# A change to a kernel

A Trainium2 kernel in raw Bass. Each change is traced through the code before it is run; then its result is given, and at the end why.

## The inputs

From the reference program:

~~~python
kernel_name = 'mk_hybrid_d1_jaxref_r4_895a68'
~~~

The reference program's inputs, by name, type and shape:

~~~text
L0_attn_a_x: float32 [2, 2048, 256]
L0_attn_a_wq: float32 [256, 256]
L0_attn_a_wk: float32 [256, 256]
L0_attn_a_wv: float32 [256, 256]
L0_attn_a_wo: float32 [256, 256]
L0_attn_b_Wqk: float32 [256, 512]
L0_attn_b_bqk: float32 [512]
L0_attn_b_Wgate: float32 [256, 16]
L0_attn_b_bgate: float32 [16]
L0_attn_b_Wproj: float32 [256, 256]
L0_attn_b_bproj: float32 [256]
L0_ffn_gate_w: float32 [8, 256]
L0_ffn_w1: float32 [8, 256, 256]
L0_ffn_w2: float32 [8, 256, 256]
~~~

## The kernel

This version passes the check below. Parts that the changes do not touch are left out, as marked.

~~~python
import concourse.bass as bass
from concourse import mybir
from contextlib import ExitStack
fp32 = mybir.dt.float32
fp16 = mybir.dt.float16
bf16 = mybir.dt.bfloat16
i32 = mybir.dt.int32
u32 = mybir.dt.uint32
ALU = mybir.AluOpType
ACT = mybir.ActivationFunctionType
AX = mybir.AxisListType
P = 128
B, S, D = 2, 2048, 256
N = B * S
TILES = N // P
SEQ_TILES = S // P
C = D // P
H = 16
HD = D // H
E = 8
F = 256
FC = F // P
CAP = N // E
EPS_LN = 1e-5
EPS_DEN = 1e-6
BIG = 1e30
ROW = D + E
WINDOWS = [max(4, 256 // 2 ** h) for h in range(H)]
REACH = [min(P, w) for w in WINDOWS]
REACH_AT = [sum(REACH[:h]) for h in range(H)]
REACH_ALL = sum(REACH)
WS = 16.0
ROUNDS = 14
ROUNDS_UNROLLED = 7
GROUPS = P // E
GT = N // GROUPS
SLOT_HI, SLOT_LO = 32, CAP // 32
PLACED = 66
def later(t, n):
    return not isinstance(t, int) or t >= n
def active(t):
    return not isinstance(t, int) or 0 <= t < TILES
def pipeline(eng, slot, first, lo, hi, last, unroll, ring):
    assert (hi - lo) % unroll == 0 and unroll % ring == 0
    for i in range(first, lo):
        slot(i, i % ring)
    with eng.Fori(0, (hi - lo) // unroll) as n:
        for u in range(unroll):
            slot(n * unroll + (lo + u), (lo + u) % ring)
    for i in range(hi, last + 1):
        slot(i, i % ring)
def head(g, j):
    return 8 * (g // 2) + 2 * j + g % 2
# ... lines 54 to 61 left out
TIED = [tied(0), tied(1)]
TIED_AT = [0, TIED[0][1]]
TIED_ALL = TIED[0][1] + TIED[1][1]
class Core:
    def __init__(self, nc, ctx):
# ... lines 67 to 74 left out
        self.eps = self.sb("eps", [P, 1], fp32)
        self.wg = self.sb("wg", [P, C, E], fp32)
        self.wg16 = self.sb("wg16", [P, 2, C, E], fp16)
        self.mask_q = self.sb("mask_q", [P, 4, 4, P], bf16)
        self.mask_k = self.sb("mask_k", [P, 4, 4, P], bf16)
        self.tied_q = self.sb("tied_q", [P, TIED_ALL], bf16)
        self.tied_k = self.sb("tied_k", [P, TIED_ALL], bf16)
    def sb(self, name, shape, dt):
        return self.ctx.enter_context(self.nc.sbuf_tensor(name, shape, dt))
    def ps(self, name):
        return self.ctx.enter_context(self.nc.psum_tensor(name, [P, 512], fp32))
def setup(nc, k, gate_wt):
    with ExitStack() as ctx:
        zeroed = nc.alloc_semaphore("zeroed")
        ready = nc.alloc_semaphore("ident_ready")
        copied = nc.alloc_semaphore("ident_copied")
        loaded = nc.alloc_semaphore("wg_loaded")
        with nc.Block() as block:
            @block.sync
            def _(sp):
                sp.dma_start(k.wg[:, :, :], gate_wt.rearrange("(c p) e -> p c e", p=P)).then_inc(loaded, 16)
                sp.wait_ge(loaded, 16)
            @block.gpsimd
            def _(pool):
                pool.memset(k.ident[:, :], 0.0).then_inc(zeroed, 1)
                pool.memset(k.half[:, :], -0.5).then_inc(zeroed, 1)
                pool.memset(k.eps[:, :], EPS_LN).then_inc(zeroed, 1)
                pool.wait_ge(zeroed, 3)
                pool.affine_select(out=k.ident[:, :], in_=k.ident[:, :], compare_op=ALU.not_equal, fill=1.0,
                                   base=0, pattern=[[-1, P]], channel_multiplier=1).then_inc(ready, 1)
            @block.vector
            def _(dve):
                dve.wait_ge(ready, 1)
                dve.tensor_copy(k.ident16[:, :], k.ident[:, :]).then_inc(copied, 1)
                dve.tensor_copy(k.identb[:, :], k.ident[:, :]).then_inc(copied, 1)
                dve.wait_ge(loaded, 16)
                dve.tensor_scalar(k.wg16[:, 0, :, :], k.wg[:, :, :], WS, None, ALU.mult).then_inc(copied, 1)
                dve.wait_ge(copied, 3)
                dve.scalar_tensor_tensor(k.wg16[:, 1, :, :], k.wg[:, :, :], WS, k.wg16[:, 0, :, :], ALU.mult,
                                         ALU.subtract).then_inc(copied, 1)
                dve.wait_ge(copied, 4)
def split_product(pe, out, x, w, all_terms=False):
    terms = [(n, m, c) for n, m in ((0, 0), (0, 1), (1, 0), (1, 1))[:4 if all_terms else 3] for c in range(C)]
    for n, m, c in terms:
        last = pe.matmul(out, x[:, n, c, :], w[:, m, c, :], start=((n, m, c) == terms[0]), stop=((n, m, c) == terms[-1]))
    return last
# ... lines 121 to 147 left out
def linear_attention(nc, k, x_in, wq, wk, wv, wo, x_base, rows):
    with ExitStack() as ctx:
        def sb(name, shape, dt=fp32):
            return ctx.enter_context(nc.sbuf_tensor("la_" + name, shape, dt))
        def sem(name):
            return nc.alloc_semaphore("la_" + name)
        w = sb("w", [P, C, 3 * D])
        w_o = sb("wo", [P, C, D])
        w16 = sb("w16", [P, 2, C, 3 * D], fp16)
        w_o16 = sb("wo16", [P, 2, C, D], fp16)
# ... lines 158 to 168 left out
        v1 = sb("v1", [P, 2, H, 2 * HD])
        qk = sb("qk", [P, 2, 2 * D])
        stack = sb("stack", [P, 2, 2, H, 4, HD], fp16)
        qS = sb("qS", [P, 2, H // 2, P], fp16)
        kS = sb("kS", [P, 2, H // 2, P], fp16)
# ... lines 174 to 183 left out
        (w_loaded, consts, cfill, dfill, x_first, x_loaded) = (sem(n) for n in (
            "w_loaded", "consts", "cfill", "dfill", "x_first", "x_loaded"))
        (stats_d, mv_d, veps_d, rstd_d, xn_d, xT_p, xT_d, qk_p, v_p, ex_d, relu_d, v_d, feat_d, hi_d, lo_d,
         qS_p, kS_p, qT_p, qS_d, kS_d, qT_d, sc_p, sc_d, out_p, outT_d, o2_p, den_d, rden_d, o_d,
         oT_p, oT_d, y_p, x1_d, kv_p, kvm_d, state_d, stats2_d, mv2_d, veps2_d, rstd2_d, xn2_d,
         x2T_p, x2T_d, lg_p, lg_d, x1_s, xn2_s, st_p, w_hi, w_lo, xlo_d, olo_d, x2lo_d) = (sem(n) for n in (
            "stats_d", "mv_d", "veps_d", "rstd_d", "xn_d", "xT_p", "xT_d", "qk_p", "v_p", "ex_d", "relu_d",
            "v_d", "feat_d", "hi_d", "lo_d", "qS_p", "kS_p", "qT_p", "qS_d", "kS_d", "qT_d", "sc_p", "sc_d",
            "out_p", "outT_d", "o2_p", "den_d", "rden_d", "o_d", "oT_p", "oT_d", "y_p", "x1_d", "kv_p",
            "kvm_d", "state_d", "stats2_d", "mv2_d", "veps2_d", "rstd2_d", "xn2_d", "x2T_p", "x2T_d",
            "lg_p", "lg_d", "x1_s", "xn2_s", "st_p", "w_hi", "w_lo",
            "xlo_d", "olo_d", "x2lo_d"))
        X, QK, V, TQ, TK, S0, S1, O = k.bank
        SC = [S0, S1]
        XCHUNK = 4
        with nc.Block() as block:
            @block.sync
            def _(sp):
                x_view = x_in.rearrange("(t p) d -> p t d", p=P)
                for g in range(TILES // XCHUNK):
                    sp.dma_start(k.x[:, g * XCHUNK:(g + 1) * XCHUNK, :],
                                 x_view[:, g * XCHUNK:(g + 1) * XCHUNK, :]).then_inc(x_first if g == 0 else x_loaded, 16)
                    if g == 0:
                        for n, wx in enumerate((wq, wk, wv)):
                            sp.dma_start(w[:, :, n * D:(n + 1) * D],
                                         wx.rearrange("(c p) n -> p c n", p=P)).then_inc(w_loaded, 16)
                        sp.dma_start(w_o[:, :, :], wo.rearrange("(c p) n -> p c n", p=P)).then_inc(w_loaded, 16)
                def slot(i, p):
                    t, q = i - 1, (p + 1) % 2
                    if active(t):
                        sp.wait_ge(x1_d, t + 1)
                        sp.dma_start(x_base[bass.ds(t * P, P), :], x1[:, q, :]).then_inc(x1_s, 16)
                        sp.wait_ge(xn2_d, t + 1)
                        sp.dma_start(rows[bass.ds(t * P, P), 0:D], xn2[:, q, :]).then_inc(xn2_s, 16)
                pipeline(sp, slot, 1, 5, 29, 32, 4, 2)
                sp.wait_ge(w_loaded, 64)
                sp.wait_ge(x1_s, 16 * TILES)
                sp.wait_ge(xn2_s, 16 * TILES)
            @block.gpsimd
            def _(pool):
# ... lines 224 to 238 left out
                def slot(i, p):
                    t, q = i + 3, (p + 1) % 2
                    if active(t):
                        pool.wait_ge(mv_d, t + 1)
                        pool.tensor_tensor(veps[:, q, 0:1], mv[:, q, 1:2], k.eps[:, :], ALU.add).then_inc(veps_d, 1)
                        pool.wait_ge(veps_d, t + 1)
                        pool.tensor_tensor(rstd[:, q, 0:1], veps[:, q, 0:1], k.half[:, :], ALU.pow).then_inc(rstd_d, 1)
                    t, q = i - 1, (p + 1) % 2
                    if active(t):
                        pool.wait_ge(mv2_d, t + 1)
                        pool.tensor_tensor(veps2[:, q, 0:1], mv2[:, q, 1:2], k.eps[:, :], ALU.add).then_inc(veps2_d, 1)
                        pool.wait_ge(veps2_d, t + 1)
                        pool.tensor_tensor(rstd2[:, q, 0:1], veps2[:, q, 0:1], k.half[:, :], ALU.pow).then_inc(rstd2_d, 1)
                pipeline(pool, slot, -3, 5, 29, 32, 4, 2)
            @block.vector
            def _(dve):
                dve.memset(state[:, :, :, :], 0.0).then_inc(dfill, 1)
                dve.memset(keep[:, :], 1.0).then_inc(dfill, 1)
                dve.memset(v1[:, :, :, :], 1.0).then_inc(dfill, 1)
                dve.memset(stack[:, :, :, :, :, :], 0.0).then_inc(dfill, 1)
                dve.wait_ge(dfill, 4)
                dve.memset(keep[:, SEQ_TILES - 1:SEQ_TILES], 0.0).then_inc(consts, 1)
                dve.wait_ge(consts, 2)
                dve.wait_ge(w_hi, 2)
                dve.scalar_tensor_tensor(w16[:, 1, :, :], w[:, :, :], WS, w16[:, 0, :, :], ALU.mult,
                                         ALU.subtract).then_inc(w_lo, 1)
                dve.scalar_tensor_tensor(w_o16[:, 1, :, :], w_o[:, :, :], WS, w_o16[:, 0, :, :], ALU.mult,
                                         ALU.subtract).then_inc(w_lo, 1)
                def slot(i, p):
                    t, q = i + 3, (p + 1) % 2
                    if active(t):
                        dve.wait_ge(x_first, 16)
                        if later(t, XCHUNK):
                            dve.wait_ge(x_loaded, 16 * (TILES // XCHUNK - 1))
                        dve.bn_stats(stats[:, q, 0:6], k.x[:, bass.ds(t, 1), :].squeeze(1)).then_inc(stats_d, 1)
                        dve.wait_ge(stats_d, t + 1)
                    t, q = i - 2, p
# ... lines 276 to 391 left out
                        dve.wait_ge(out_p, t)
                    dve.tensor_tensor(sc[:, g, :, :], SC[g % 2][:, :].rearrange("p (h t) -> p h t", t=P),
                                      causal[:, :].unsqueeze(1).broadcast_to([P, 4, P]), ALU.mult).then_inc(sc_d, 1)
                pipeline(dve, slot, -3, 5, 29, 33, 4, 2)
            @block.scalar
            def _(act):
                act.wait_ge(w_loaded, 64)
                act.activation(w16[:, 0, :, :], w[:, :, :], ACT.Copy, scale=WS).then_inc(w_hi, 1)
                act.activation(w_o16[:, 0, :, :], w_o[:, :, :], ACT.Copy, scale=WS).then_inc(w_hi, 1)
                act.wait_ge(consts, 2)
                def slot(i, p):
                    t, q = i + 1, (p + 1) % 2
                    if active(t):
# ... lines 405 to 464 left out
                pipeline(act, slot, -2, 5, 29, 33, 4, 2)
            @block.tensor
            def _(pe):
                pe.wait_ge(w_lo, 2)
                pe.wait_ge(consts, 2)
                def transpose2(bank, src, done):
                    for c in range(C):
                        last = pe.transpose(bank[:, c * P:(c + 1) * P], src[:, c * P:(c + 1) * P], k.ident[:, :])
                    last.then_inc(done, 1)
# ... lines 474 to 491 left out
                def slot(i, p):
# ... lines 493 to 600 left out
                    if active(t):
                        pe.wait_ge(x2lo_d, t + 1)
                        split_product(pe, X[:, 0:E], x2T[:, q, :, :, :], k.wg16[:, :, :, :], all_terms=True).then_inc(lg_p, 1)
                pipeline(pe, slot, -2, 5, 29, 33, 4, 2)
def router(nc, k, name, rows, lists, masks):
    THRESHOLD = 0.9
    OUTSIDE = -16.0
    FAR = float(N)
    with ExitStack() as ctx:
        def sb(n, shape, dt=fp32):
            return ctx.enter_context(nc.sbuf_tensor(f"{name}_{n}", shape, dt))
        def sem(n):
            return nc.alloc_semaphore(f"{name}_{n}")
# ... lines 614 to 654 left out
        v, fill, consts, exps_d, key_p, count_d, sum_p, place_p, onehot_d, list_p, score_s, list_s, keyt_d, placed = (
            sem(n) for n in ("v", "fill", "consts", "exps_d", "key_p", "count_d", "sum_p", "place_p", "onehot_d",
                             "list_p", "score_s", "list_s", "keyt_d", "placed"))
        shift_d, score_d, masks_d, units_d, ahead_d = (sem(n) for n in ("shift_d", "score_d", "masks_d", "units_d", "ahead_d"))
        KEY, SUM, PLACE, LIST = k.bank[0:4]
        by_tile = "p j e t -> p t j e"
        with nc.Block() as block:
            @block.gpsimd
            def _(pool):
                pool.memset(ahead[:, :, :, :], 0.0).then_inc(ahead_d, 1)
                for n in range(ROUNDS + 1):
                    for m in range(3):
                        pool.memset(units[:, n, m:m + 1], (m + 1) * 4.0 ** (1 - n)).then_inc(units_d, 1)
                pool.memset(block16[:, :], 1.0).then_inc(fill, 1)
                pool.memset(before16[:, :], 1.0).then_inc(fill, 1)
                pool.iota(token_i[:, :, :, :], pattern=[[P, 2], [0, E], [2 * P, GROUPS]], base=-(N // 2),
                          channel_multiplier=1).then_inc(fill, 1)
                pool.wait_ge(fill, 3)
                for n, m in enumerate((block16, before16)):
                    mv = m[:, :].rearrange("p (e g) -> p e g", e=E)
                    pool.affine_select(out=mv, in_=mv, compare_op=ALU.is_ge, fill=0.0, base=0,
                                       pattern=[[-GROUPS, E], [0, GROUPS]], channel_multiplier=1).then_inc(fill, 1)
                    pool.wait_ge(fill, 4 + 2 * n)
                    if n == 0:
                        pool.affine_select(out=mv, in_=mv, compare_op=ALU.is_ge, fill=0.0, base=GROUPS - 1,
                                           pattern=[[GROUPS, E], [0, GROUPS]], channel_multiplier=-1).then_inc(fill, 1)
                    else:
                        pool.affine_select(out=mv, in_=mv, compare_op=ALU.is_gt, fill=0.0, base=0,
                                           pattern=[[GROUPS, E], [1, GROUPS]], channel_multiplier=-1).then_inc(fill, 1)
                    pool.wait_ge(fill, 5 + 2 * n)
                pool.tensor_copy(token[:, :, :, :], token_i[:, :, :, :]).then_inc(consts, 1)
                if masks:
                    window_masks(k, pool, masks_d)
            @block.sync
            def _(sp):
                sp.wait_ge(score_d, 1)
                sp.dma_start(rows[:, D:ROW].rearrange("(t p) e -> p t e", p=P), score[:, :, :]).then_inc(score_s, 16)
                sp.wait_ge(placed, 1)
                sp.dma_start(lists.rearrange("e (h l) -> h e l", h=SLOT_HI),
                             listed[:, :].rearrange("h (e l) -> h e l", e=E)).then_inc(list_s, 16)
                sp.wait_ge(list_s, 16)
                sp.wait_ge(score_s, 16)
            @block.scalar
            def _(act):
                act.wait_ge(shift_d, 1)
                act.activation(exps[:, :, :], shifted[:, :, :], ACT.Exp).then_inc(exps_d, 1)
            @block.tensor
            def _(pe):
                pe.wait_ge(keyt_d, 1)
                for j in range(2):
                    last = pe.transpose(KEY[:, j * P:(j + 1) * P], key_t[:, j, :, :].rearrange("p e t -> p (e t)"), k.ident[:, :])
                last.then_inc(key_p, 1)
                pe.wait_ge(consts, 1)
                with pe.Fori(0, ROUNDS // ROUNDS_UNROLLED) as n:
                    for u in range(ROUNDS_UNROLLED):
                        pe.wait_ge(count_d, n * ROUNDS_UNROLLED + (u + 1))
                        pe.matmul(SUM[:, 0:3], block16[:, :], count[:, :], start=True, stop=True).then_inc(sum_p, 1)
                pe.wait_ge(count_d, ROUNDS + 1)
                pe.matmul(SUM[:, 0:1], block16[:, :], count[:, 0:1], start=True, stop=True).then_inc(sum_p, 1)
                for n in (2, 3):
                    pe.wait_ge(count_d, ROUNDS + n)
                    pe.matmul(SUM[:, 0:1], before16[:, :], count[:, 0:1], start=True, stop=True).then_inc(sum_p, 1)
                pe.wait_ge(v, PLACED)
                for j in range(2):
                    last = pe.transpose(PLACE[:, j * P:(j + 1) * P], place[:, j * P:(j + 1) * P], k.ident[:, :])
                last.then_inc(place_p, 1)
                pe.wait_ge(onehot_d, 1)
                for e in range(E):
                    for n in range(TILES):
                        c = (n // GROUPS) * P + e * GROUPS + n % GROUPS
                        last = pe.matmul(LIST[0:SLOT_HI, e * SLOT_LO:(e + 1) * SLOT_LO], is_hi[:, :, c], lo_token[:, :, c],
                                         start=(n == 0), stop=(n == TILES - 1))
                last.then_inc(list_p, 1)
# ... lines 728 to 825 left out
def experts(nc, k, name, rows, lists, w1t, w2t, total):
    SUB = CAP // P
    with ExitStack() as ctx:
        def sb(n, shape, dt=fp32):
            return ctx.enter_context(nc.sbuf_tensor(f"{name}_{n}", shape, dt))
        def sem(n):
            return nc.alloc_semaphore(f"{name}_{n}")
        RING = 3
        assert (E - 2) % RING == 0
        index = sb("index", [P, E, SUB], u32)
        rowsb = sb("rows", [P, RING, SUB, ROW])
# ... lines 837 to 845 left out
        XB, UB, DB = k.bank[0:2], k.bank[2:4], k.bank[4:6]
# ... lines 847 to 854 left out
            def _(sp):
                sp.dma_start(index[:, :, :], lists.rearrange("e (p s) -> p e s", p=P).bitcast(u32)).then_inc(index_l, 16)
                def body(e, q, turn):
                    if later(e, 2):
                        sp.wait_ge(down_p, (e - 1) * 2)
                    sp.dma_start(w1[:, q, :, :], w1t[bass.ds(e * D, D), :].rearrange("(c p) f -> p c f", p=P)).then_inc(w_l[q], 16)
                    sp.dma_start(w2[:, q, :, :], w2t[bass.ds(e * F, F), :].rearrange("(c p) d -> p c d", p=P)).then_inc(w_l[q], 16)
                over(sp, body)
                sp.wait_ge(scatter_s, E * SUB * 16)
            @block.gpsimd
            def _(pool):
                def gather(e):
                    for s in range(SUB):
                        pool.indirect_dma_start(
                            out=rowsb[:, e % RING, s, :], out_offset=None, in_=rows,
                            in_offset=bass.IndirectOffsetOnAxis(ap=index[:, e, s:s + 1], axis=0),
                            compute_op=ALU.bypass).then_inc(gather_l[e % RING], 16)
                def scatter(e, q):
                    pool.wait_ge(y_d, (e + 1) * 2)
                    if later(e, 1):
                        pool.wait_ge(scatter_s, e * SUB * 16)
                    for s in range(SUB):
                        pool.indirect_dma_start(
                            out=total, out_offset=bass.IndirectOffsetOnAxis(ap=index[:, e, s:s + 1], axis=0),
                            in_=y[:, q, s, :], in_offset=None,
                            compute_op=ALU.add).then_inc(scatter_s, 16)
                pool.wait_ge(index_l, 16)
                for e in range(RING):
                    gather(e)
                for e in range(E):
                    scatter(e, e % RING)
                    if e + RING < E:
                        gather(e + RING)
            @block.scalar
            def _(act):
                def body(e, q, turn):
                    for c in range(C):
                        act.wait_ge(xT_p, e * C + (c + 1))
                        if later(e, 2):
                            act.wait_ge(up_p, (e - 1) * FC)
                        act.activation(xT[:, q, c, :], XB[c][:, :], ACT.Copy).then_inc(xT_d, 1)
                    for f in range(FC):
                        act.wait_ge(up_p, e * FC + (f + 1))
                        if later(e, 2):
                            act.wait_ge(down_p, (e - 1) * 2)
                        act.activation(hid[:, q, f, :], UB[f][:, :], ACT.Gelu).then_inc(hid_d, 1)
                over(act, body)
            @block.vector
            def _(dve):
                def body(e, q, turn):
                    for half in range(2):
                        dve.wait_ge(down_p, e * 2 + (half + 1))
                        if later(e, 2):
                            dve.wait_ge(scatter_s, (e - 1) * SUB * 16)
                        for s in range(2 * half, 2 * half + 2):
                            last = dve.tensor_scalar(y[:, q, s, :], DB[half][:, (s % 2) * D:(s % 2 + 1) * D],
                                                     rowsb[:, q, s, bass.ds(D + e, 1)], None, ALU.mult)
                        last.then_inc(y_d, 1)
                over(dve, body)
# ... lines 914 to 939 left out
                                                 w2[:, q, f, :], start=(f == 0), stop=(f == FC - 1))
                        last.then_inc(down_p, 1)
                over(pe, body)
def windowed_attention(nc, k, x_in, wqk, bqk, w_gate, b_gate, w_proj, b_proj, x_base, rows):
    SCALE = float(HD) ** -0.5
    TOP = 2.0 ** 14
    with ExitStack() as ctx:
        def sb(name, shape, dt=fp32):
            return ctx.enter_context(nc.sbuf_tensor("wa_" + name, shape, dt))
        def sem(name):
            return nc.alloc_semaphore("wa_" + name)
        w = sb("w", [P, C, 2 * D])
        w_g = sb("w_g", [P, C, H])
        w_p = sb("w_p", [P, C, D])
        w16 = sb("w16", [P, 2, C, 2 * D], fp16)
        w_g16 = sb("w_g16", [P, 2, C, H], fp16)
        w_p16 = sb("w_p16", [P, 2, C, D], fp16)
        b_qk = sb("b_qk", [P, 2 * D])
        b_g = sb("b_g", [P, H])
        b_p = sb("b_p", [P, D])
        mask_q, mask_k, tied_q, tied_k = k.mask_q, k.mask_k, k.tied_q, k.tied_k
        pen = sb("pen", [P, 2, TILES])
        penalty = sb("penalty", [P, 2, 2])
# ... lines 963 to 968 left out
        v1 = sb("v1", [P, 4, H, 2 * HD])
        stack = sb("stack", [P, 2, 2, H, 4, HD], fp16)
        qS = sb("qS", [P, 2, H // 2, P], fp16)
        qM = sb("qM", [P, 2, H // 2, P], fp16)
        kS = sb("kS", [P, 4, H // 2, P], fp16)
# ... lines 974 to 985 left out
        x1 = sb("x1", [P, 2, D])
        xn2 = sb("xn2", [P, 2, D])
        x2T = sb("x2T", [P, 2, 2, C, P], fp16)
        NAMES = ("w_loaded", "x_first", "x_loaded", "fill", "dfill", "consts", "stats_d", "mv_d", "veps_d", "rstd_d", "xn_d",
                 "xT_p", "xT_d", "qk_p", "gl_p", "qk_d", "gl_d", "gm_d", "gn_d", "gex_d", "ginv_d", "v_d", "hi_d", "lo_d",
                 "qS_p", "kS_p", "qS_d", "kS_d", "m_p", "red_d", "mall_d", "mhead_d", "mneg_d", "mS_p", "mS_d", "t_p", "exp_d",
                 "out_p", "outT_d", "o2_p", "rden_d", "gate_d", "o_d", "oT_p", "oT_d", "y_p", "xb_d", "x1_d", "stats2_d",
                 "mv2_d", "veps2_d", "rstd2_d", "xn2_d", "x2T_p", "x2T_d", "lg_p", "lg_d", "x1_s", "xn2_s", "w_hi", "w_lo",
                 "xlo_d", "olo_d", "x2lo_d")
        (w_loaded, x_first, x_loaded, fill, dfill, consts, stats_d, mv_d, veps_d, rstd_d, xn_d,
         xT_p, xT_d, qk_p, gl_p, qk_d, gl_d, gm_d, gn_d, gex_d, ginv_d, v_d, hi_d, lo_d,
         qS_p, kS_p, qS_d, kS_d, m_p, red_d, mall_d, mhead_d, mneg_d, mS_p, mS_d, t_p, exp_d,
         out_p, outT_d, o2_p, rden_d, gate_d, o_d, oT_p, oT_d, y_p, xb_d, x1_d, stats2_d,
         mv2_d, veps2_d, rstd2_d, xn2_d, x2T_p, x2T_d, lg_p, lg_d, x1_s, xn2_s, w_hi, w_lo, xlo_d, olo_d, x2lo_d) = (sem(n) for n in NAMES)
        X, QK, T1, M0, M1, P0, P1, O = k.bank
        MB, PB = [M0, M1], [P0, P1]
        XCHUNK = 4
        LO, HI, LAST = 5, 29, TILES + 2
        def at_tile(t):
            return k.x[:, bass.ds(t, 1), :].squeeze(1)
        with nc.Block() as block:
            @block.sync
            def _(sp):
                x_view = x_in.rearrange("(t p) d -> p t d", p=P)
                for g in range(TILES // XCHUNK):
                    sp.dma_start(k.x[:, g * XCHUNK:(g + 1) * XCHUNK, :],
                                 x_view[:, g * XCHUNK:(g + 1) * XCHUNK, :]).then_inc(x_first if g == 0 else x_loaded, 16)
                    if g == 0:
                        sp.dma_start(w[:, :, :], wqk.rearrange("(c p) n -> p c n", p=P)).then_inc(w_loaded, 16)
                        sp.dma_start(w_g[:, :, :], w_gate.rearrange("(c p) n -> p c n", p=P)).then_inc(w_loaded, 16)
                        sp.dma_start(w_p[:, :, :], w_proj.rearrange("(c p) n -> p c n", p=P)).then_inc(w_loaded, 16)
                        for dst, src in ((b_qk, bqk), (b_g, b_gate), (b_p, b_proj)):
                            sp.dma_start(dst[:, :], src.partition_broadcast(P)).then_inc(w_loaded, 16)
                def slot(i, p):
                    t = i - 2
                    if active(t):
                        sp.wait_ge(x1_d, t + 1)
                        sp.dma_start(x_base[bass.ds(t * P, P), :], x1[:, p % 2, :]).then_inc(x1_s, 16)
                        sp.wait_ge(xn2_d, t + 1)
                        sp.dma_start(rows[bass.ds(t * P, P), 0:D], xn2[:, p % 2, :]).then_inc(xn2_s, 16)
                pipeline(sp, slot, 2, LO, HI, LAST, 4, 4)
                sp.wait_ge(w_loaded, 6 * 16)
                sp.wait_ge(x1_s, 16 * TILES)
                sp.wait_ge(xn2_s, 16 * TILES)
            @block.gpsimd
            def _(pool):
                pool.wait_ge(w_loaded, 6 * 16)
                def slot(i, p):
                    t, q = i + 2, p % 2
                    if active(t):
                        pool.wait_ge(mv_d, t + 1)
                        pool.tensor_tensor(veps[:, q, 0:1], mv[:, q, 1:2], k.eps[:, :], ALU.add).then_inc(veps_d, 1)
                        pool.wait_ge(veps_d, t + 1)
                        pool.tensor_tensor(rstd[:, q, 0:1], veps[:, q, 0:1], k.half[:, :], ALU.pow).then_inc(rstd_d, 1)
                    t, q = i, p % 2
                    if active(t):
                        pool.wait_ge(xn_d, t + 1)
                        if later(t, 2):
                            pool.wait_ge(x1_d, t - 1)
                        pool.tensor_tensor(xb[:, q, :], at_tile(t), b_p[:, :], ALU.add).then_inc(xb_d, 1)
                    t, q = i - 2, p % 2
                    if active(t):
                        pool.wait_ge(mv2_d, t + 1)
                        pool.tensor_tensor(veps2[:, q, 0:1], mv2[:, q, 1:2], k.eps[:, :], ALU.add).then_inc(veps2_d, 1)
                        pool.wait_ge(veps2_d, t + 1)
                        pool.tensor_tensor(rstd2[:, q, 0:1], veps2[:, q, 0:1], k.half[:, :], ALU.pow).then_inc(rstd2_d, 1)
                pipeline(pool, slot, -2, LO, HI, LAST, 4, 4)
            @block.vector
            def _(dve):
                dve.memset(v1[:, :, :, :], 1.0).then_inc(dfill, 1)
                dve.memset(stack[:, :, :, :, :, :], 0.0).then_inc(dfill, 1)
                dve.memset(kS[:, :, :, :], 0.0).then_inc(dfill, 1)
                dve.memset(pen[:, :, :], 0.0).then_inc(dfill, 1)
                dve.wait_ge(dfill, 4)
                dve.memset(stack[:, :, 1, :, 3, 0], TOP).then_inc(dfill, 1)
                for b in range(B):
                    dve.memset(pen[:, 0, b * SEQ_TILES:b * SEQ_TILES + 1], -BIG).then_inc(dfill, 1)
                    dve.memset(pen[:, 1, b * SEQ_TILES:b * SEQ_TILES + 2], -BIG).then_inc(dfill, 1)
                dve.wait_ge(dfill, 9)
                dve.memset(gsum[:, :, :], 0.0).then_inc(consts, 1)
                dve.wait_ge(w_loaded, 6 * 16)
                dve.wait_ge(w_hi, 3)
                for split, whole in ((w16, w), (w_g16, w_g), (w_p16, w_p)):
                    dve.scalar_tensor_tensor(split[:, 1, :, :], whole[:, :, :], WS, split[:, 0, :, :], ALU.mult,
                                             ALU.subtract).then_inc(w_lo, 1)
                def maxima(t, g):
                    dve.wait_ge(m_p, t * 6 + (g + 1))
                    bank = MB[g % 2]
                    if g < 4:
                        dve.reduce_max(mdiag[:, 4 * g:4 * g + 4], bank[:, :].rearrange("p (h s) -> p h s", s=P),
                                       AX.X).then_inc(red_d, 1)
                        return
                    strips = [s for s in TIED[g - 4][0] if s[0] < 8]
                    for h, back, n, at in strips:
                        dst = mtied[:, place_of(h):place_of(h) + 1] if back == 1 else mfar[:, 0:1]
                        dve.reduce_max(dst, bank[:, at:at + n], AX.X)
                    at = [s[3] for s in TIED[g - 4][0] if s[0] >= 8][0]
                    n = REACH[H - 1]
                    first = place_of(8 + g - 4)
                    dve.reduce_max(mtied[:, first:first + 4], bank[:, at:at + 4 * n].rearrange("p (h s) -> p h s", s=n),
                                   AX.X).then_inc(red_d, 1)
                def slot(i, p):
# ... lines 1088 to 1122 left out
                        maxima(t, 2)
                    t, q = i + 2, p % 2
                    if active(t):
                        dve.wait_ge(x_first, 16)
                        if later(t, XCHUNK):
                            dve.wait_ge(x_loaded, 16 * (TILES // XCHUNK - 1))
                        dve.bn_stats(stats[:, q, 0:6], at_tile(t)).then_inc(stats_d, 1)
                        dve.wait_ge(stats_d, t + 1)
# ... lines 1131 to 1228 left out
                pipeline(dve, slot, -2, LO, HI, LAST, 4, 4)
            @block.scalar
            def _(act):
                act.wait_ge(w_loaded, 6 * 16)
                for high, whole in ((w16, w), (w_g16, w_g), (w_p16, w_p)):
                    act.activation(high[:, 0, :, :], whole[:, :, :], ACT.Copy, scale=WS).then_inc(w_hi, 1)
                act.wait_ge(consts, 1)
                def expo(t, par, n, g):
                    act.wait_ge(t_p, t * 6 + (n + 1))
                    if n < 2:
                        width = TIED[n][1]
# ... lines 1240 to 1319 left out
                pipeline(act, slot, -1, LO, HI, LAST, 4, 4)
            @block.tensor
            def _(pe):
                pe.wait_ge(w_lo, 3)
                pe.wait_ge(consts, 1)
                def transpose2(bank, src, done):
                    for c in range(C):
                        last = pe.transpose(bank[:, c * P:(c + 1) * P], src[:, c * P:(c + 1) * P], k.ident[:, :])
                    last.then_inc(done, 1)
# ... lines 1329 to 1493 left out
def hybrid_block(nc, x, wq, wk, wv, wo, wqk, bqk, w_gate, b_gate, w_proj, b_proj, gate_wt, w1t, w2t, out):
    def scratch(name, shape, dt):
        return nc.dram_tensor(name, shape, dt, kind="Internal").ap()
    middle = scratch("middle", [N, D], fp32)
    with ExitStack() as ctx:
        k = Core(nc, ctx)
        rows, lists = scratch("rows_a", [N, ROW], fp32), scratch("lists_a", [E, CAP], i32)
        with nc.cleanup_on_exit():
            setup(nc, k, gate_wt)
            linear_attention(nc, k, x, wq, wk, wv, wo, middle, rows)
        with nc.cleanup_on_exit():
            router(nc, k, "ra", rows, lists, masks=True)
            experts(nc, k, "fa", rows, lists, w1t, w2t, middle)
        rows, lists = scratch("rows_b", [N, ROW], fp32), scratch("lists_b", [E, CAP], i32)
        with nc.cleanup_on_exit():
            windowed_attention(nc, k, middle, wqk, bqk, w_gate, b_gate, w_proj, b_proj, out, rows)
        with nc.cleanup_on_exit():
            router(nc, k, "rb", rows, lists, masks=False)
            experts(nc, k, "fb", rows, lists, w1t, w2t, out)
def kernel(**inputs):
    import numpy as np
# ... lines 1515 to 1538 left out
    for name, value in b.items():
        value = np.ascontiguousarray(value)
        arrays[f"in_{name}_dram"] = value
        args.append(nc.dram_tensor(f"in_{name}_dram", value.shape, mybir.dt.from_np(value.dtype), kind="ExternalInput").ap())
    args.append(nc.dram_tensor("out_dram", [N, D], fp32, kind="ExternalOutput").ap())
# ... lines 1544 to 1547 left out
~~~

## The check

Each version is built for the chip and then run in the instruction-level simulator with its race detector on. The run must end, and the outputs must be finite and agree with the reference within bounds. A version can fail by a data race, a semaphore race, a deadlock, NaN or inf, wrong values, a read of memory that it has not written, or a refusal by the build. The simulator fills memory that was never written with NaN and refuses most reads of bytes that still belong to an earlier tile.

## Change 1, to the kernel above

~~~diff
--- before.py
+++ after.py
@@ -75,6 +75,10 @@
         self.eps = self.sb("eps", [P, 1], fp32)
         self.wg = self.sb("wg", [P, C, E], fp32)
         self.wg16 = self.sb("wg16", [P, 2, C, E], fp16)
+        self.w, self.w16 = self.sb("w", [P, C, 2 * D], fp32), self.sb("w16", [P, 2, C, 2 * D], fp16)
+        self.w_g, self.w_g16 = self.sb("w_g", [P, C, H], fp32), self.sb("w_g16", [P, 2, C, H], fp16)
+        self.w_p, self.w_p16 = self.sb("w_p", [P, C, D], fp32), self.sb("w_p16", [P, 2, C, D], fp16)
+        self.b_qk, self.b_g, self.b_p = (self.sb(n, [P, m], fp32) for n, m in (("b_qk", 2 * D), ("b_g", H), ("b_p", D)))
         self.mask_q = self.sb("mask_q", [P, 4, 4, P], bf16)
         self.mask_k = self.sb("mask_k", [P, 4, 4, P], bf16)
         self.tied_q = self.sb("tied_q", [P, TIED_ALL], bf16)
@@ -186,13 +190,13 @@
         (stats_d, mv_d, veps_d, rstd_d, xn_d, xT_p, xT_d, qk_p, v_p, ex_d, relu_d, v_d, feat_d, hi_d, lo_d,
          qS_p, kS_p, qT_p, qS_d, kS_d, qT_d, sc_p, sc_d, out_p, outT_d, o2_p, den_d, rden_d, o_d,
          oT_p, oT_d, y_p, x1_d, kv_p, kvm_d, state_d, stats2_d, mv2_d, veps2_d, rstd2_d, xn2_d,
-         x2T_p, x2T_d, lg_p, lg_d, x1_s, xn2_s, st_p, w_hi, w_lo, xlo_d, olo_d, x2lo_d) = (sem(n) for n in (
+         x2T_p, x2T_d, lg_p, lg_d, x1_s, xn2_s, st_p, w_hi, w_lo, xlo_d, olo_d, x2lo_d, wo_loaded) = (sem(n) for n in (
             "stats_d", "mv_d", "veps_d", "rstd_d", "xn_d", "xT_p", "xT_d", "qk_p", "v_p", "ex_d", "relu_d",
             "v_d", "feat_d", "hi_d", "lo_d", "qS_p", "kS_p", "qT_p", "qS_d", "kS_d", "qT_d", "sc_p", "sc_d",
             "out_p", "outT_d", "o2_p", "den_d", "rden_d", "o_d", "oT_p", "oT_d", "y_p", "x1_d", "kv_p",
             "kvm_d", "state_d", "stats2_d", "mv2_d", "veps2_d", "rstd2_d", "xn2_d", "x2T_p", "x2T_d",
             "lg_p", "lg_d", "x1_s", "xn2_s", "st_p", "w_hi", "w_lo",
-            "xlo_d", "olo_d", "x2lo_d"))
+            "xlo_d", "olo_d", "x2lo_d", "wo_loaded"))
         X, QK, V, TQ, TK, S0, S1, O = k.bank
         SC = [S0, S1]
         XCHUNK = 4
@@ -200,14 +204,14 @@
             @block.sync
             def _(sp):
                 x_view = x_in.rearrange("(t p) d -> p t d", p=P)
-                for g in range(TILES // XCHUNK):
+                sp.dma_start(k.x[:, 0:1, :], x_view[:, 0:1, :]).then_inc(x_first, 16)
+                for n, wx in enumerate((wq, wk, wv)):
+                    sp.dma_start(w[:, :, n * D:(n + 1) * D], wx.rearrange("(c p) n -> p c n", p=P)).then_inc(w_loaded, 16)
+                sp.dma_start(k.x[:, 1:XCHUNK, :], x_view[:, 1:XCHUNK, :]).then_inc(x_first, 16)
+                sp.dma_start(w_o[:, :, :], wo.rearrange("(c p) n -> p c n", p=P)).then_inc(wo_loaded, 16)
+                for g in range(1, TILES // XCHUNK):
                     sp.dma_start(k.x[:, g * XCHUNK:(g + 1) * XCHUNK, :],
-                                 x_view[:, g * XCHUNK:(g + 1) * XCHUNK, :]).then_inc(x_first if g == 0 else x_loaded, 16)
-                    if g == 0:
-                        for n, wx in enumerate((wq, wk, wv)):
-                            sp.dma_start(w[:, :, n * D:(n + 1) * D],
-                                         wx.rearrange("(c p) n -> p c n", p=P)).then_inc(w_loaded, 16)
-                        sp.dma_start(w_o[:, :, :], wo.rearrange("(c p) n -> p c n", p=P)).then_inc(w_loaded, 16)
+                                 x_view[:, g * XCHUNK:(g + 1) * XCHUNK, :]).then_inc(x_loaded, 16)
                 def slot(i, p):
                     t, q = i - 1, (p + 1) % 2
                     if active(t):
@@ -216,7 +220,8 @@
                         sp.wait_ge(xn2_d, t + 1)
                         sp.dma_start(rows[bass.ds(t * P, P), 0:D], xn2[:, q, :]).then_inc(xn2_s, 16)
                 pipeline(sp, slot, 1, 5, 29, 32, 4, 2)
-                sp.wait_ge(w_loaded, 64)
+                sp.wait_ge(w_loaded, 48)
+                sp.wait_ge(wo_loaded, 16)
                 sp.wait_ge(x1_s, 16 * TILES)
                 sp.wait_ge(xn2_s, 16 * TILES)
             @block.gpsimd
@@ -254,20 +259,15 @@
             def _(dve):
                 dve.memset(state[:, :, :, :], 0.0).then_inc(dfill, 1)
                 dve.memset(keep[:, :], 1.0).then_inc(dfill, 1)
-                dve.memset(v1[:, :, :, :], 1.0).then_inc(dfill, 1)
-                dve.memset(stack[:, :, :, :, :, :], 0.0).then_inc(dfill, 1)
+                dve.memset(v1[:, :, :, HD:2 * HD], 1.0).then_inc(dfill, 1)
+                dve.memset(stack[:, :, :, :, 3, :].rearrange("p q n h d -> p (q n) h d"), 0.0).then_inc(dfill, 1)
                 dve.wait_ge(dfill, 4)
                 dve.memset(keep[:, SEQ_TILES - 1:SEQ_TILES], 0.0).then_inc(consts, 1)
                 dve.wait_ge(consts, 2)
-                dve.wait_ge(w_hi, 2)
-                dve.scalar_tensor_tensor(w16[:, 1, :, :], w[:, :, :], WS, w16[:, 0, :, :], ALU.mult,
-                                         ALU.subtract).then_inc(w_lo, 1)
-                dve.scalar_tensor_tensor(w_o16[:, 1, :, :], w_o[:, :, :], WS, w_o16[:, 0, :, :], ALU.mult,
-                                         ALU.subtract).then_inc(w_lo, 1)
                 def slot(i, p):
                     t, q = i + 3, (p + 1) % 2
                     if active(t):
-                        dve.wait_ge(x_first, 16)
+                        dve.wait_ge(x_first, 32 if later(t, 1) else 16)
                         if later(t, XCHUNK):
                             dve.wait_ge(x_loaded, 16 * (TILES // XCHUNK - 1))
                         dve.bn_stats(stats[:, q, 0:6], k.x[:, bass.ds(t, 1), :].squeeze(1)).then_inc(stats_d, 1)
@@ -392,11 +392,18 @@
                         dve.wait_ge(out_p, t)
                     dve.tensor_tensor(sc[:, g, :, :], SC[g % 2][:, :].rearrange("p (h t) -> p h t", t=P),
                                       causal[:, :].unsqueeze(1).broadcast_to([P, 4, P]), ALU.mult).then_inc(sc_d, 1)
-                pipeline(dve, slot, -3, 5, 29, 33, 4, 2)
+                slot(-3, 1)
+                dve.wait_ge(w_hi, 2)
+                dve.scalar_tensor_tensor(w16[:, 1, :, :], w[:, :, :], WS, w16[:, 0, :, :], ALU.mult,
+                                         ALU.subtract).then_inc(w_lo, 1)
+                dve.scalar_tensor_tensor(w_o16[:, 1, :, :], w_o[:, :, :], WS, w_o16[:, 0, :, :], ALU.mult,
+                                         ALU.subtract).then_inc(w_lo, 1)
+                pipeline(dve, slot, -2, 5, 29, 33, 4, 2)
             @block.scalar
             def _(act):
-                act.wait_ge(w_loaded, 64)
+                act.wait_ge(w_loaded, 48)
                 act.activation(w16[:, 0, :, :], w[:, :, :], ACT.Copy, scale=WS).then_inc(w_hi, 1)
+                act.wait_ge(wo_loaded, 16)
                 act.activation(w_o16[:, 0, :, :], w_o[:, :, :], ACT.Copy, scale=WS).then_inc(w_hi, 1)
                 act.wait_ge(consts, 2)
                 def slot(i, p):
@@ -465,7 +472,6 @@
                 pipeline(act, slot, -2, 5, 29, 33, 4, 2)
             @block.tensor
             def _(pe):
-                pe.wait_ge(w_lo, 2)
                 pe.wait_ge(consts, 2)
                 def transpose2(bank, src, done):
                     for c in range(C):
@@ -601,8 +607,10 @@
                     if active(t):
                         pe.wait_ge(x2lo_d, t + 1)
                         split_product(pe, X[:, 0:E], x2T[:, q, :, :, :], k.wg16[:, :, :, :], all_terms=True).then_inc(lg_p, 1)
-                pipeline(pe, slot, -2, 5, 29, 33, 4, 2)
-def router(nc, k, name, rows, lists, masks):
+                slot(-2, 0)
+                pe.wait_ge(w_lo, 2)
+                pipeline(pe, slot, -1, 5, 29, 33, 4, 2)
+def router(nc, k, name, rows, lists, window=None):
     THRESHOLD = 0.9
     OUTSIDE = -16.0
     FAR = float(N)
@@ -656,6 +664,7 @@
             sem(n) for n in ("v", "fill", "consts", "exps_d", "key_p", "count_d", "sum_p", "place_p", "onehot_d",
                              "list_p", "score_s", "list_s", "keyt_d", "placed"))
         shift_d, score_d, masks_d, units_d, ahead_d = (sem(n) for n in ("shift_d", "score_d", "masks_d", "units_d", "ahead_d"))
+        w_loaded, w_hi, w_lo = sem("w_loaded"), sem("w_hi"), sem("w_lo")
         KEY, SUM, PLACE, LIST = k.bank[0:4]
         by_tile = "p j e t -> p t j e"
         with nc.Block() as block:
@@ -683,10 +692,25 @@
                                            pattern=[[GROUPS, E], [1, GROUPS]], channel_multiplier=-1).then_inc(fill, 1)
                     pool.wait_ge(fill, 5 + 2 * n)
                 pool.tensor_copy(token[:, :, :, :], token_i[:, :, :, :]).then_inc(consts, 1)
-                if masks:
+                if window:
                     window_masks(k, pool, masks_d)
+                    pool.wait_ge(w_hi, 3)
+                    for split, whole in ((k.w16, k.w), (k.w_g16, k.w_g), (k.w_p16, k.w_p)):
+                        for c in range(C):
+                            pool.tensor_scalar(whole[:, c, :], whole[:, c, :], WS, None, ALU.mult).then_inc(w_lo, 1)
+                    pool.wait_ge(w_lo, 3 * C)
+                    for split, whole in ((k.w16, k.w), (k.w_g16, k.w_g), (k.w_p16, k.w_p)):
+                        pool.tensor_tensor(split[:, 1, :, :], whole[:, :, :], split[:, 0, :, :], ALU.subtract).then_inc(w_lo, 1)
+                    pool.wait_ge(w_lo, 3 * C + 3)
             @block.sync
             def _(sp):
+                if window:
+                    wqk, bqk, w_gate, b_gate, w_proj, b_proj = window
+                    for dst, src in ((k.w, wqk), (k.w_g, w_gate), (k.w_p, w_proj)):
+                        sp.dma_start(dst[:, :, :], src.rearrange("(c p) n -> p c n", p=P)).then_inc(w_loaded, 16)
+                    for dst, src in ((k.b_qk, bqk), (k.b_g, b_gate), (k.b_p, b_proj)):
+                        sp.dma_start(dst[:, :], src.partition_broadcast(P)).then_inc(w_loaded, 16)
+                    sp.wait_ge(w_loaded, 6 * 16)
                 sp.wait_ge(score_d, 1)
                 sp.dma_start(rows[:, D:ROW].rearrange("(t p) e -> p t e", p=P), score[:, :, :]).then_inc(score_s, 16)
                 sp.wait_ge(placed, 1)
@@ -698,6 +722,10 @@
             def _(act):
                 act.wait_ge(shift_d, 1)
                 act.activation(exps[:, :, :], shifted[:, :, :], ACT.Exp).then_inc(exps_d, 1)
+                if window:
+                    act.wait_ge(w_loaded, 6 * 16)
+                    for split, whole in ((k.w16, k.w), (k.w_g16, k.w_g), (k.w_p16, k.w_p)):
+                        act.activation(split[:, 0, :, :], whole[:, :, :], ACT.Copy, scale=WS).then_inc(w_hi, 1)
             @block.tensor
             def _(pe):
                 pe.wait_ge(keyt_d, 1)
@@ -940,7 +968,7 @@
                                                  w2[:, q, f, :], start=(f == 0), stop=(f == FC - 1))
                         last.then_inc(down_p, 1)
                 over(pe, body)
-def windowed_attention(nc, k, x_in, wqk, bqk, w_gate, b_gate, w_proj, b_proj, x_base, rows):
+def windowed_attention(nc, k, x_in, x_base, rows):
     SCALE = float(HD) ** -0.5
     TOP = 2.0 ** 14
     with ExitStack() as ctx:
@@ -948,15 +976,7 @@
             return ctx.enter_context(nc.sbuf_tensor("wa_" + name, shape, dt))
         def sem(name):
             return nc.alloc_semaphore("wa_" + name)
-        w = sb("w", [P, C, 2 * D])
-        w_g = sb("w_g", [P, C, H])
-        w_p = sb("w_p", [P, C, D])
-        w16 = sb("w16", [P, 2, C, 2 * D], fp16)
-        w_g16 = sb("w_g16", [P, 2, C, H], fp16)
-        w_p16 = sb("w_p16", [P, 2, C, D], fp16)
-        b_qk = sb("b_qk", [P, 2 * D])
-        b_g = sb("b_g", [P, H])
-        b_p = sb("b_p", [P, D])
+        w16, w_g16, w_p16, b_qk, b_g, b_p = k.w16, k.w_g16, k.w_p16, k.b_qk, k.b_g, k.b_p
         mask_q, mask_k, tied_q, tied_k = k.mask_q, k.mask_k, k.tied_q, k.tied_k
         pen = sb("pen", [P, 2, TILES])
         penalty = sb("penalty", [P, 2, 2])
@@ -986,17 +1006,17 @@
         x1 = sb("x1", [P, 2, D])
         xn2 = sb("xn2", [P, 2, D])
         x2T = sb("x2T", [P, 2, 2, C, P], fp16)
-        NAMES = ("w_loaded", "x_first", "x_loaded", "fill", "dfill", "consts", "stats_d", "mv_d", "veps_d", "rstd_d", "xn_d",
+        NAMES = ("x_first", "x_loaded", "fill", "dfill", "consts", "stats_d", "mv_d", "veps_d", "rstd_d", "xn_d",
                  "xT_p", "xT_d", "qk_p", "gl_p", "qk_d", "gl_d", "gm_d", "gn_d", "gex_d", "ginv_d", "v_d", "hi_d", "lo_d",
                  "qS_p", "kS_p", "qS_d", "kS_d", "m_p", "red_d", "mall_d", "mhead_d", "mneg_d", "mS_p", "mS_d", "t_p", "exp_d",
                  "out_p", "outT_d", "o2_p", "rden_d", "gate_d", "o_d", "oT_p", "oT_d", "y_p", "xb_d", "x1_d", "stats2_d",
-                 "mv2_d", "veps2_d", "rstd2_d", "xn2_d", "x2T_p", "x2T_d", "lg_p", "lg_d", "x1_s", "xn2_s", "w_hi", "w_lo",
+                 "mv2_d", "veps2_d", "rstd2_d", "xn2_d", "x2T_p", "x2T_d", "lg_p", "lg_d", "x1_s", "xn2_s",
                  "xlo_d", "olo_d", "x2lo_d")
-        (w_loaded, x_first, x_loaded, fill, dfill, consts, stats_d, mv_d, veps_d, rstd_d, xn_d,
+        (x_first, x_loaded, fill, dfill, consts, stats_d, mv_d, veps_d, rstd_d, xn_d,
          xT_p, xT_d, qk_p, gl_p, qk_d, gl_d, gm_d, gn_d, gex_d, ginv_d, v_d, hi_d, lo_d,
          qS_p, kS_p, qS_d, kS_d, m_p, red_d, mall_d, mhead_d, mneg_d, mS_p, mS_d, t_p, exp_d,
          out_p, outT_d, o2_p, rden_d, gate_d, o_d, oT_p, oT_d, y_p, xb_d, x1_d, stats2_d,
-         mv2_d, veps2_d, rstd2_d, xn2_d, x2T_p, x2T_d, lg_p, lg_d, x1_s, xn2_s, w_hi, w_lo, xlo_d, olo_d, x2lo_d) = (sem(n) for n in NAMES)
+         mv2_d, veps2_d, rstd2_d, xn2_d, x2T_p, x2T_d, lg_p, lg_d, x1_s, xn2_s, xlo_d, olo_d, x2lo_d) = (sem(n) for n in NAMES)
         X, QK, T1, M0, M1, P0, P1, O = k.bank
         MB, PB = [M0, M1], [P0, P1]
         XCHUNK = 4
@@ -1007,15 +1027,11 @@
             @block.sync
             def _(sp):
                 x_view = x_in.rearrange("(t p) d -> p t d", p=P)
-                for g in range(TILES // XCHUNK):
+                sp.dma_start(k.x[:, 0:1, :], x_view[:, 0:1, :]).then_inc(x_first, 16)
+                sp.dma_start(k.x[:, 1:XCHUNK, :], x_view[:, 1:XCHUNK, :]).then_inc(x_first, 16)
+                for g in range(1, TILES // XCHUNK):
                     sp.dma_start(k.x[:, g * XCHUNK:(g + 1) * XCHUNK, :],
-                                 x_view[:, g * XCHUNK:(g + 1) * XCHUNK, :]).then_inc(x_first if g == 0 else x_loaded, 16)
-                    if g == 0:
-                        sp.dma_start(w[:, :, :], wqk.rearrange("(c p) n -> p c n", p=P)).then_inc(w_loaded, 16)
-                        sp.dma_start(w_g[:, :, :], w_gate.rearrange("(c p) n -> p c n", p=P)).then_inc(w_loaded, 16)
-                        sp.dma_start(w_p[:, :, :], w_proj.rearrange("(c p) n -> p c n", p=P)).then_inc(w_loaded, 16)
-                        for dst, src in ((b_qk, bqk), (b_g, b_gate), (b_p, b_proj)):
-                            sp.dma_start(dst[:, :], src.partition_broadcast(P)).then_inc(w_loaded, 16)
+                                 x_view[:, g * XCHUNK:(g + 1) * XCHUNK, :]).then_inc(x_loaded, 16)
                 def slot(i, p):
                     t = i - 2
                     if active(t):
@@ -1024,12 +1040,12 @@
                         sp.wait_ge(xn2_d, t + 1)
                         sp.dma_start(rows[bass.ds(t * P, P), 0:D], xn2[:, p % 2, :]).then_inc(xn2_s, 16)
                 pipeline(sp, slot, 2, LO, HI, LAST, 4, 4)
-                sp.wait_ge(w_loaded, 6 * 16)
                 sp.wait_ge(x1_s, 16 * TILES)
                 sp.wait_ge(xn2_s, 16 * TILES)
             @block.gpsimd
             def _(pool):
-                pool.wait_ge(w_loaded, 6 * 16)
+                pool.memset(v1[:, :, :, :], 1.0).then_inc(fill, 1)
+                pool.memset(kS[:, :, :, :], 0.0).then_inc(fill, 1)
                 def slot(i, p):
                     t, q = i + 2, p % 2
                     if active(t):
@@ -1052,22 +1068,16 @@
                 pipeline(pool, slot, -2, LO, HI, LAST, 4, 4)
             @block.vector
             def _(dve):
-                dve.memset(v1[:, :, :, :], 1.0).then_inc(dfill, 1)
-                dve.memset(stack[:, :, :, :, :, :], 0.0).then_inc(dfill, 1)
-                dve.memset(kS[:, :, :, :], 0.0).then_inc(dfill, 1)
+                dve.memset(stack[:, :, :, :, 3, :].rearrange("p q n h d -> p (q n) h d"), 0.0).then_inc(dfill, 1)
                 dve.memset(pen[:, :, :], 0.0).then_inc(dfill, 1)
-                dve.wait_ge(dfill, 4)
+                dve.wait_ge(dfill, 2)
                 dve.memset(stack[:, :, 1, :, 3, 0], TOP).then_inc(dfill, 1)
                 for b in range(B):
                     dve.memset(pen[:, 0, b * SEQ_TILES:b * SEQ_TILES + 1], -BIG).then_inc(dfill, 1)
                     dve.memset(pen[:, 1, b * SEQ_TILES:b * SEQ_TILES + 2], -BIG).then_inc(dfill, 1)
-                dve.wait_ge(dfill, 9)
+                dve.wait_ge(dfill, 7)
                 dve.memset(gsum[:, :, :], 0.0).then_inc(consts, 1)
-                dve.wait_ge(w_loaded, 6 * 16)
-                dve.wait_ge(w_hi, 3)
-                for split, whole in ((w16, w), (w_g16, w_g), (w_p16, w_p)):
-                    dve.scalar_tensor_tensor(split[:, 1, :, :], whole[:, :, :], WS, split[:, 0, :, :], ALU.mult,
-                                             ALU.subtract).then_inc(w_lo, 1)
+                dve.wait_ge(fill, 2)
                 def maxima(t, g):
                     dve.wait_ge(m_p, t * 6 + (g + 1))
                     bank = MB[g % 2]
@@ -1123,7 +1133,7 @@
                         maxima(t, 2)
                     t, q = i + 2, p % 2
                     if active(t):
-                        dve.wait_ge(x_first, 16)
+                        dve.wait_ge(x_first, 32 if later(t, 1) else 16)
                         if later(t, XCHUNK):
                             dve.wait_ge(x_loaded, 16 * (TILES // XCHUNK - 1))
                         dve.bn_stats(stats[:, q, 0:6], at_tile(t)).then_inc(stats_d, 1)
@@ -1229,10 +1239,8 @@
                 pipeline(dve, slot, -2, LO, HI, LAST, 4, 4)
             @block.scalar
             def _(act):
-                act.wait_ge(w_loaded, 6 * 16)
-                for high, whole in ((w16, w), (w_g16, w_g), (w_p16, w_p)):
-                    act.activation(high[:, 0, :, :], whole[:, :, :], ACT.Copy, scale=WS).then_inc(w_hi, 1)
                 act.wait_ge(consts, 1)
+                act.wait_ge(fill, 2)
                 def expo(t, par, n, g):
                     act.wait_ge(t_p, t * 6 + (n + 1))
                     if n < 2:
@@ -1320,8 +1328,8 @@
                 pipeline(act, slot, -1, LO, HI, LAST, 4, 4)
             @block.tensor
             def _(pe):
-                pe.wait_ge(w_lo, 3)
                 pe.wait_ge(consts, 1)
+                pe.wait_ge(fill, 2)
                 def transpose2(bank, src, done):
                     for c in range(C):
                         last = pe.transpose(bank[:, c * P:(c + 1) * P], src[:, c * P:(c + 1) * P], k.ident[:, :])
@@ -1502,13 +1510,13 @@
             setup(nc, k, gate_wt)
             linear_attention(nc, k, x, wq, wk, wv, wo, middle, rows)
         with nc.cleanup_on_exit():
-            router(nc, k, "ra", rows, lists, masks=True)
+            router(nc, k, "ra", rows, lists, window=(wqk, bqk, w_gate, b_gate, w_proj, b_proj))
             experts(nc, k, "fa", rows, lists, w1t, w2t, middle)
         rows, lists = scratch("rows_b", [N, ROW], fp32), scratch("lists_b", [E, CAP], i32)
         with nc.cleanup_on_exit():
-            windowed_attention(nc, k, middle, wqk, bqk, w_gate, b_gate, w_proj, b_proj, out, rows)
+            windowed_attention(nc, k, middle, out, rows)
         with nc.cleanup_on_exit():
-            router(nc, k, "rb", rows, lists, masks=False)
+            router(nc, k, "rb", rows, lists)
             experts(nc, k, "fb", rows, lists, w1t, w2t, out)
 def kernel(**inputs):
     import numpy as np
~~~

### Trace

**Step 1. The diff in order.**
- Core gains fp32 and fp16 `w`, `w_g`, `w_p` plus `b_qk`, `b_g`, `b_p`.
- linear_attention gains semaphore `wo_loaded`. Its first four x tiles become two DMAs (`0:1`, `1:XCHUNK`), both on `x_first`, and `w_loaded` counts 48.
- Its DVE memsets of `v1` and `stack` shrink, `w_lo` work moves after `slot(-3, 1)`, and the stats wait becomes 16 or 32.
- ACT waits 48 and then `wo_loaded`. PE takes `wait_ge(w_lo, 2)` after `slot(-2, 0)`.
- router takes `window`, loads and splits the attention weights, and has new `w_loaded`, `w_hi`, `w_lo`.
- windowed_attention drops its weight loads and splits. It splits its first x load in two on `x_first`, and moves the `v1`, `kS` memsets to Pool under `fill`.
- hybrid_block passes the arguments.

**Step 2. Space and names.** The new tensors per partition are w 4096, w16 4096, w_g 128, w_g16 128, w_p 2048, w_p16 2048, b_qk 2048, b_g 64 and b_p 1024, which is 15680 bytes. They leave windowed_attention and are now also live in the other phases. The total cannot be formed, since tensor lists are left out. The printed linear_attention tensors come to about 40 KiB and `k.x` to 32 KiB, far from the limit as far as can be read. Names "w" and "la_w" differ. No printed clash appears.

**Step 3. linear_attention weights.** Three DMAs give `w_loaded` 48, and ACT waits 48, the full count, before `w16[:, 0]`. `wo_loaded` has one DMA and a wait of 16. DVE's `wait_ge(w_hi, 2)` covers both high halves and, through them, `w` and `w_o`. Could this order deadlock? ACT's two copies need only DMAs, and DVE's `slot(-3, 1)` has t = 0 in its first stage. The printed part needs x and Pool, not PE. The parity is right: -3 % 2 = 1 and -2 % 2 = 0. PE's `slot(-2, 0)` runs before `w_lo`. Whether it reads `w16` is in left-out lines, so nothing is concluded there.

**Step 4. Smaller memsets.** `v1[:, :, :, HD:2 * HD]` still increments `dfill`, and so does `stack[..., 3, :]`, so `wait_ge(dfill, 4)` holds. Merging q and n is legal, because the q stride is twice the n stride. Indices 0 to 2 of `stack` and the first HD columns of `v1` must be written per tile. Those writers are left out.

**Step 5. Router splitting.** Six DMAs give `w_loaded` 96, and both SP and ACT wait 96. ACT raises `w_hi` to 3, and Pool then scales `whole[:, c, :]` in place. Does that overlap ACT's reads? No: `pool.wait_ge(w_hi, 3)` follows all three ACT reads. The scaling makes 3 * 2 = 6 increments, Pool waits 6, subtracts, and waits 9. Both waits name full counts. All operands are SBUF, so the GPSIMD ban on PSUM is not touched. Shapes are [P, C, n] on both sides. Multiplying by 16 matches the old `WS` product. ACT's earlier `shift_d` wait does not depend on Pool's new tail in any printed line.

**Step 6. windowed_attention setup.** Pool's two memsets bring `fill` to 2, and DVE, ACT and PE each wait 2. DVE: two memsets, wait 2, then one TOP plus 2 * 2 pen writes makes 7, matching `wait_ge(dfill, 7)`. The removed waits on weights are replaced by the router block, where SP waits 96 and Pool waits 9 before the later phase. `b_p` on Pool is covered likewise, provided a block's end joins the engines, on which the passing kernel's phase handoffs rest too. The printed Pool code does not touch `v1` or `kS` again, and no old `w_hi`, `w_lo` or `w_loaded` use remains in view.

**Step 7. The two x DMAs on one semaphore.** In windowed_attention SP issues
`sp.dma_start(k.x[:, 0:1, :], x_view[:, 0:1, :]).then_inc(x_first, 16)` and, directly after it,
`sp.dma_start(k.x[:, 1:XCHUNK, :], x_view[:, 1:XCHUNK, :]).then_inc(x_first, 16)`.
No SP wait lies between them. DVE at i = -2 has t = 0, so `later(0, 1)` is False and it executes `wait_ge(x_first, 16)`, then `bn_stats` on tile 0. At i = -1, t = 1 and the wait is 32, the full count. Inside the loop t is a register expression, `later` is True, and 32 is again used. Tiles from 4 on add `x_loaded` 7 * 16 = 112, also the full count.

Can the value 16 arise without DMA one being complete? The Trainium skill's DMA page says a transfer's up to 16 engines finish independently and each posts its own +1. It warns that two in-flight DMAs sharing a semaphore can let a threshold pass before the earlier one has landed, because the later one's early completions fill the count. It also denies FIFO completion per issuing engine. For example, 12 increments from DMA one and 4 from DMA two make 16 while four engines' shares of tile 0 are absent.

**Step 8. The same in linear_attention.** SP issues tile 0 on `x_first`, three weight DMAs on `w_loaded`, then `k.x[:, 1:XCHUNK, :]` on `x_first`. The weight DMAs put distance between the two but no wait. DVE's first `slot(-3, 1)` takes threshold 16. The old code had one DMA on `x_first`, and its remaining chunks on `x_loaded` were awaited only at 112. So the old thresholds had a unique set of increments, and the new 16 does not. No printed line orders the second DMA after DVE's wait, since SP's first wait, on `x1_d`, comes later.

**Step 9. A limit of the evidence.** Left-out lines hold the waits on `x1_s` and `xn2_s` that guard buffer reuse. Whether passing code already tolerates a partial count on a DMA stream cannot be seen there. The printed partial count in experts, `scatter_s` at `(e - 1) * SUB * 16`, is ordered: `scatter(e - 1)` itself waits for that count before it issues.

**Step 10. Weighing.** The weight move, the counts 48, 9 and 7, and `fill` all close. What stays open is the wait for 16 on `x_first`, which increments of two unordered DMAs can meet, first in linear_attention and again in windowed_attention. A detector would be expected to report the semaphore before any data mismatch, and the forecast is a semaphore race. The remaining doubt is whether the detector treats DMAs of one queue as completing in order.

Verdict before the run: it fails with a semaphore race (chance of passing: 27 in 100).

### Result

The version failed with a semaphore race.

~~~text
SemaphoreRace: DVE (I-356) waits for semaphore $108 la_x_first >= 16, which can be met by SP (I-90) (incremented it to 16) and also by SP (I-94) (incremented it to 32): on hardware the wait may pass after either.
~~~

## Trying a fix

Step 8 found this: DVE (I-356) waits for 16 on semaphore $108 la_x_first, which SP (I-90) and SP (I-94) both increment, unordered. The later x DMA needs its own semaphore. Step 7's windowed_attention copy gets the same repair, preserving the early start on tile 0.

~~~diff
--- before.py
+++ after.py
@@ -186,6 +186,6 @@
         xn2 = sb("xn2", [P, 2, D])
         x2T = sb("x2T", [P, 2, 2, C, P], fp16)
-        (w_loaded, consts, cfill, dfill, x_first, x_loaded) = (sem(n) for n in (
-            "w_loaded", "consts", "cfill", "dfill", "x_first", "x_loaded"))
+        (w_loaded, consts, cfill, dfill, x_first, x_rest, x_loaded) = (sem(n) for n in (
+            "w_loaded", "consts", "cfill", "dfill", "x_first", "x_rest", "x_loaded"))
         (stats_d, mv_d, veps_d, rstd_d, xn_d, xT_p, xT_d, qk_p, v_p, ex_d, relu_d, v_d, feat_d, hi_d, lo_d,
          qS_p, kS_p, qT_p, qS_d, kS_d, qT_d, sc_p, sc_d, out_p, outT_d, o2_p, den_d, rden_d, o_d,
@@ -208,5 +208,5 @@
                 for n, wx in enumerate((wq, wk, wv)):
                     sp.dma_start(w[:, :, n * D:(n + 1) * D], wx.rearrange("(c p) n -> p c n", p=P)).then_inc(w_loaded, 16)
-                sp.dma_start(k.x[:, 1:XCHUNK, :], x_view[:, 1:XCHUNK, :]).then_inc(x_first, 16)
+                sp.dma_start(k.x[:, 1:XCHUNK, :], x_view[:, 1:XCHUNK, :]).then_inc(x_rest, 16)
                 sp.dma_start(w_o[:, :, :], wo.rearrange("(c p) n -> p c n", p=P)).then_inc(wo_loaded, 16)
                 for g in range(1, TILES // XCHUNK):
@@ -268,5 +268,7 @@
                     t, q = i + 3, (p + 1) % 2
                     if active(t):
-                        dve.wait_ge(x_first, 32 if later(t, 1) else 16)
+                        dve.wait_ge(x_first, 16)
+                        if later(t, 1):
+                            dve.wait_ge(x_rest, 16)
                         if later(t, XCHUNK):
                             dve.wait_ge(x_loaded, 16 * (TILES // XCHUNK - 1))
@@ -1007,5 +1009,5 @@
         xn2 = sb("xn2", [P, 2, D])
         x2T = sb("x2T", [P, 2, 2, C, P], fp16)
-        NAMES = ("x_first", "x_loaded", "fill", "dfill", "consts", "stats_d", "mv_d", "veps_d", "rstd_d", "xn_d",
+        NAMES = ("x_first", "x_rest", "x_loaded", "fill", "dfill", "consts", "stats_d", "mv_d", "veps_d", "rstd_d", "xn_d",
                  "xT_p", "xT_d", "qk_p", "gl_p", "qk_d", "gl_d", "gm_d", "gn_d", "gex_d", "ginv_d", "v_d", "hi_d", "lo_d",
                  "qS_p", "kS_p", "qS_d", "kS_d", "m_p", "red_d", "mall_d", "mhead_d", "mneg_d", "mS_p", "mS_d", "t_p", "exp_d",
@@ -1013,5 +1015,5 @@
                  "mv2_d", "veps2_d", "rstd2_d", "xn2_d", "x2T_p", "x2T_d", "lg_p", "lg_d", "x1_s", "xn2_s",
                  "xlo_d", "olo_d", "x2lo_d")
-        (x_first, x_loaded, fill, dfill, consts, stats_d, mv_d, veps_d, rstd_d, xn_d,
+        (x_first, x_rest, x_loaded, fill, dfill, consts, stats_d, mv_d, veps_d, rstd_d, xn_d,
          xT_p, xT_d, qk_p, gl_p, qk_d, gl_d, gm_d, gn_d, gex_d, ginv_d, v_d, hi_d, lo_d,
          qS_p, kS_p, qS_d, kS_d, m_p, red_d, mall_d, mhead_d, mneg_d, mS_p, mS_d, t_p, exp_d,
@@ -1029,5 +1031,5 @@
                 x_view = x_in.rearrange("(t p) d -> p t d", p=P)
                 sp.dma_start(k.x[:, 0:1, :], x_view[:, 0:1, :]).then_inc(x_first, 16)
-                sp.dma_start(k.x[:, 1:XCHUNK, :], x_view[:, 1:XCHUNK, :]).then_inc(x_first, 16)
+                sp.dma_start(k.x[:, 1:XCHUNK, :], x_view[:, 1:XCHUNK, :]).then_inc(x_rest, 16)
                 for g in range(1, TILES // XCHUNK):
                     sp.dma_start(k.x[:, g * XCHUNK:(g + 1) * XCHUNK, :],
@@ -1134,5 +1136,7 @@
                     t, q = i + 2, p % 2
                     if active(t):
-                        dve.wait_ge(x_first, 32 if later(t, 1) else 16)
+                        dve.wait_ge(x_first, 16)
+                        if later(t, 1):
+                            dve.wait_ge(x_rest, 16)
                         if later(t, XCHUNK):
                             dve.wait_ge(x_loaded, 16 * (TILES // XCHUNK - 1))
~~~

Each x_first and x_rest now has one DMA and a full-count wait of 16, so only that DMA can meet its wait. Tile 0 needs x_first alone, and tiles 1 to 3 add x_rest. One semaphore more per phase should fit. The main risk is a second fault in left-out lines, such as a stack or v1 region no longer cleared, or PE reading weights in slot(-2, 0). A pass is still the likelier outcome. Chance of passing: 84 in 100.

The patched version passed the check.

The run confirms that the message is gone and that no other fault shows in the simulator; the patched version was not run on a chip. The patch cures the fault: each wait for 16 is the full count of one DMA. It takes one more semaphore in each of the two phases, and tile 0 still starts without the other three tiles. The windowed_attention hunks were not tested alone. The left-out lines that the forecast named as a risk brought no failure.

## Why change 1 failed

The deciding rule: where DMAs raise the semaphore, a wait for at least a count is safe only if each increment it does not count is ordered after the wait or after the increments that it counts. The Trainium skill's page on DMA gives the ground, and by it the same could happen on a chip; that was not run. In the passing kernel one DMA alone incremented `x_first`, so 16 was its full count.

The trace in hindsight. The forecast was right. Steps 7 and 8 decided it, and both hold; step 8 names the place that the message reports. The counts recompute: 15680 bytes, 48, 96, 6 and 9 on `w_lo`, 7 on `dfill`, 112 on `x_loaded`. The need of Pool that step 3 reads in DVE's first stage is not in its printed lines, which wait only on x loads and `stats_d`. Step 3 left PE's `slot(-2, 0)` open, step 4 the writers of the `stack` and `v1` parts no longer filled, step 9 other waits, all on left-out lines; step 6 leaned on a join at block end. The result settles the doubt in step 10 for this wait: the detector does not take the increments of these two DMAs of one queue on `x_first` as landing in order. The patched version keeps those other edits, so in the simulator they hold.

To carry over. When two DMAs increment one semaphore, as after one load is split, check whether a consumer waits for less than their sum. Unless the second DMA's increments are ordered after that wait or after the first DMA's full count, the partial count does not say which DMA landed.
